# A change to a kernel

A Trainium2 kernel in raw Bass. Each change is traced through the code before it is run; then its result is given, and at the end why.

## The inputs

From the reference program:

~~~python
kernel_name = 'mk_adaln_d1_jaxref_r8_2cc42c'
~~~

The reference program's inputs, by name, type and shape:

~~~text
L0_attn_x: float32 [4, 512, 128]
L0_attn_Wq: float32 [128, 128]
L0_attn_bq: float32 [128]
L0_attn_Wk: float32 [128, 128]
L0_attn_bk: float32 [128]
L0_attn_Wv: float32 [128, 128]
L0_attn_bv: float32 [128]
L0_attn_Wo: float32 [128, 128]
L0_attn_bo: float32 [128]
L0_ffn_Wm: float32 [128, 128]
L0_ffn_bm: float32 [128]
L0_ffn_expert_emb: float32 [16, 16]
L0_ffn_W1: float32 [16, 16, 64]
L0_ffn_b1: float32 [16, 64]
L0_ffn_W2: float32 [16, 64, 16]
L0_ffn_b2: float32 [16, 16]
L0_ffn_Wo: float32 [128, 128]
L0_ffn_bo: float32 [128]
L0_c: float32 [4, 128]
L0_wmod: float32 [128, 768]
~~~

## The kernel

This version passes the check below. Parts that the changes do not touch are left out, as marked.

~~~python
from contextlib import ExitStack
import numpy as np
import concourse.bass as bass
from concourse import mybir
ALU = mybir.AluOpType
ACT = mybir.ActivationFunctionType
AX = mybir.AxisListType
BF16 = mybir.dt.bfloat16
F32 = mybir.dt.float32
P = 128
NB, T, D = 4, 512, 128
TT = T // P
NH, HS = 16, 8
NR = HS // 2
NP = NH // 2
BLK = 64
NS = T // BLK
NG = 2
GP = NP // NG
VW = P // GP
FH, FD, NE, FI = 8, 16, 16, 64
# ... lines 22 to 29 left out
PARTS_R = (0, 1, 2, 0, 1, 0)
# ... lines 31 to 43 left out
LN_LINKS, ROPE_LINKS, SHIFT_LINKS, NORM_LINKS, SPLIT_LINKS, ROUTE_LINKS = 7, 4, 4, 2, 3, (0, 5, 10, 14)
# ... lines 45 to 59 left out
STEPS = [(2 * q + hp, half) for q in range(FH // 4) for half in range(2) for hp in range(2)]
EH = NEP // 2
UNITS = NG * NU + len(STEPS) * EH
RING = 8
CONSUMED = NG * NSS + 2 * len(STEPS)
GMS = 2 * FH
HALVES = 2 * len(STEPS)
MAXIMA = [[("max", g, u) for u in range(len(MAX_UNITS))] for g in range(NG)]
MAXIMA = MAXIMA[0] + MAXIMA[1][:6] + [("mT", 0)] + MAXIMA[1][6:] + [("mT", 1)]
CHUNKS = {}
for t in range(2, HALVES + 1):
    CHUNKS[t] = MAXIMA[(len(MAXIMA) - 1) * (t - 2) // (HALVES - 1):(len(MAXIMA) - 1) * (t - 1) // (HALVES - 1)]
CHUNKS[HALVES + 1] = MAXIMA[-1:]
CB0_AT = HALVES - 2
CB0_LATE, CB1_EARLY = HALVES - 1, HALVES - 1
# ... lines 75 to 77 left out
UNITS0 = [[("max", g, u) for u in range(len(MAX_UNITS))] for g in range(NG)]
# ... lines 79 to 81 left out
def slots():
    order = [("early", k) for k in range(2)]
    late = []
    for g in range(NG):
        for i in range(NSS):
            order += [(part, g, u) for u in range(NU) if SCORE_UNITS[u][0] == i and (g or u >= EARLY) for part in ("half", "scores")]
# ... lines 88 to 91 left out
def columns_of(slot):
    if slot[0] == "early":
        return EARLY * T
    if slot[0] in ("half", "scores"):
# ... lines 96 to 107 left out
def opening():
    def ahead(uses):
        return [("second", use) for use in uses]
    parts = [PREPARE + ["v"] + ahead(PREPARE), ALONE]
    parts += [[use if phase == "first" else (phase, use) for uses in WOVEN.values() for phase, use in uses]]
    parts[2] += ahead(["v", ("oT", 0), ("oT", 1)])
    parts += [ahead(LEFT[:-2]), ahead(LEFT[-2:])]
# ... lines 115 to 128 left out
for t in range(2, HALVES + 2):
    MIDDLE += ["cb0"] * (t == CB0_AT) + CHUNKS[t]
MIDDLE += ["cb1", "fo"]
MISC = {("first", 0): OPENING, ("loop", 0): MIDDLE, ("loop", 1): MIDDLE,
# ... lines 133 to 137 left out
for phase, uses in MISC.items():
# ... lines 139 to 141 left out
SOFT, EXPERT = NG * NU, len(STEPS) * EH
CONSUMER = {"softmax": [u // NU * NSS + SCORE_UNITS[u % NU][0] for u in range(SOFT)],
            "experts": [2 * (u // EH) + 1 for u in range(EXPERT)]}
GROUPS = {"softmax": NG * NSS, "experts": 2 * len(STEPS)}
assert SOFT % 2 == 0 and EXPERT % 2 == 0
def softmax_at(m, turn=None):
    if turn is None and m == 0:
        return 0, 0, None
    b = m - 1 if turn is None else turn
    return UNITS * b + SOFT, CONSUMED * b + GROUPS["softmax"], "experts"
def experts_at(b, last=False):
    if last:
        return UNITS * b + SOFT, CONSUMED * b + GROUPS["softmax"], "experts"
    return UNITS * b + 2 * SOFT, CONSUMED * b + 2 * GROUPS["softmax"], "softmax"
# ... lines 156 to 159 left out
K_BLOCKS = [(c, a, j) for c, j in enumerate(PARTS_R) for a in range(2)]
STACKED = {"k_dense": 16 * NC, "q_block0": 16 * len(Q_BLOCKS[0]), "q_block1": 16 * len(Q_BLOCKS[1]), "q_dense": 16 * NC, "k_block": 32 * NC}
FROM_SCALAR = 3
ENDS = [("", slice(0, T // 2), slice(0, TT // 2)), ("+", slice(T // 2, T), slice(TT // 2, TT))]
CREDIT = {
    "misc_read": 2, "ring_read": 2, "nm_ready": NG,
    "k_dense_stacked": STACKED["k_dense"], "q_block0_stacked": 0, "q_block1_stacked": STACKED["q_block1"], "q_dense_stacked": STACKED["q_dense"],
    "k_block_stacked": 0, "shift_stacked0": 96,
    "shift_stacked1": 96, "t_stacked": 16 * NC, "gm_ready0": GMS // 2, "gm_ready1": GMS // 2, "biased": GMS // 2, "stored": 16,
}
def build(nc, x, pack_a, pack_b, pack_c, w1_rows, shift_ones, out):
    with ExitStack() as ctx:
        def sb(name, shape, dt=F32):
            return ctx.enter_context(nc.sbuf_tensor(name, shape, dt))
        big = ctx.enter_context(nc.psum_tensor("big", [P, 4, T], F32))
# ... lines 175 to 184 left out
        xs = sb("xs", [P, NB, TT, D])
# ... lines 186 to 188 left out
        minus_half = sb("minus_half", [P, TT])
# ... lines 190 to 201 left out
        stats = sb("stats", [P, 2, TT, 6])
        mean = sb("mean", [P, 2, TT])
        var = sb("var", [P, 2, TT])
        rpow = sb("rpow", [P, 2, TT])
        rtmp = sb("rtmp", [P, 2, TT])
        rstd = sb("rstd", [P, 2, TT])
        xn = sb("xn", [P, TT, D])
# ... lines 209 to 218 left out
        mx = sb("mx", [P, NG, GP, NS])
        nm = sb("nm", [GP * NS, NG, 3, P], BF16)
        nmr = sb("nmr", [GP * NS, P])
        ring = sb("ring", [P, RING, 2 * T])
        osb = sb("osb", [P, T])
        rden = sb("rden", [P, NG, TT * GP, 2])
        y = sb("y", [P, TT, NG, GP, 2, HS])
        yT = sb("yT", [P, T])
        xb = sb("xb", [P, TT, D])
        x1 = sb("x1", [P, TT, D])
        x1b = sb("x1b", [P, TT, D])
# ... lines 230 to 233 left out
        lg = sb("lg", [P, TT * FH, NE])
        ex = sb("ex", [P, TT * FH, NE])
        first = sb("first", [P, TT * FH, NE])
        second = sb("second", [P, TT * FH, NE])
        top = sb("top", [P, TT * FH])
        tot = sb("tot", [P, TT * FH])
        rtot = sb("rtot", [P, TT * FH])
# ... lines 241 to 249 left out
        osum_of = [t.rearrange("p (t h) e -> p t (h e)", t=TT) for t in lg_of]
# ... lines 251 to 261 left out
        w1p = gm[:, 6, :].bitcast(BF16)
        s = {n: ctx.enter_context(nc.semaphore(n)) for n in (
            "a_loaded", "b_loaded", "c_loaded", "x0_loaded", "x1_loaded", "x_loaded", "w1_loaded", "ones_loaded",
            "nought_ready", "zeroed", "cleared", "k_block_cleared", "spare_cleared", "mod_linked", "marks", "tabled", "shapes_ready", "exp_ready", "abs_ready", "sil_ready", "mod_ready",
            "gates_filled", "setup_link", "modb_ready", "w1_ready", "summed", "rows_cleared", "tokens_one",
            "var_ready", "pow_ready", "xn_ready", "out_gates", "w1_rounded", "w1_less", "expert_gates", "xb_ready", "x1b_ready",
            "misc_filled", "misc_read", "ring_filled", "ring_read", "consumed", "acc_read",
# ... lines 269 to 275 stand in the diff
            if here[0] in HOSTS:
                host = HOSTS[here[0]]
                return MISC_START[host] + MISC[host].index((here[0], name))
            return MISC_START[here] + MISC[here].index(name)
        def bank(here, name):
            n = use_of(here, name)
            if here[0] in ("first", "second"):
# ... lines 283 to 285 left out
        def wait_bank_free(eng, here, name):
            if here[0] in ("first", "second"):
                before = OPENING_PREVIOUS[use_of(here, name)]
                if before is not None:
                    eng.wait_ge(s["misc_read"], before + 1 + CREDIT["misc_read"])
# ... lines 291 to 294 left out
        def wait_read(eng, here, name):
            eng.wait_ge(s["misc_read"], use_of(here, name) + 1 + CREDIT["misc_read"])
        def wait_stacked(eng, stack, b):
            name = f"{stack}_stacked"
            if isinstance(b, int) and b * STACKED[stack] + CREDIT[name] == 0:
                return
            eng.wait_ge(s[name], b * STACKED[stack] + CREDIT[name])
# ... lines 302 to 308 left out
        def wait_softmax_over(eng, m, turn=None):
            if turn is not None:
                wait_consumed(eng, softmax_at(None, turn), GROUPS["softmax"] - 1)
            elif m:
                wait_consumed(eng, softmax_at(m - 1), GROUPS["softmax"] - 1)
# ... lines 314 to 322 left out
        def shift_rows(eng, b, g, halves=range(2)):
            eng.wait_ge(s["nm_ready"], b * NG + g + 1 + CREDIT["nm_ready"])
            for a in halves:
                for j in range(3):
                    r = 3 * a + j
                    eng.dma_start(q_dense_of[b][r:r + 1, GP * g:GP * g + GP, :],
                                  nm[:, g, j, BLK * a:BLK * a + BLK]).then_inc(shift_stacked[g], 16)
# ... lines 330 to 342 left out
        def _(sp):
            xv = x.rearrange("b (t p) d -> p b t d", p=P)
            sp.dma_start(xs[:, 0], xv[:, 0]).then_inc(s["x0_loaded"], 16)
            sp.dma_start(cc[:, :], pack_c).then_inc(s["c_loaded"], 16)
            sp.dma_start(ca[:, :], pack_a).then_inc(s["a_loaded"], 16)
            sp.dma_start(xs[:, 1], xv[:, 1]).then_inc(s["x1_loaded"], 16)
            sp.dma_start(w1f, w1_rows).then_inc(s["w1_loaded"], 16)
            sp.dma_start(cb[:, :], pack_b).then_inc(s["b_loaded"], 16)
            for b in range(2, NB):
                sp.dma_start(xs[:, b], xv[:, b]).then_inc(s["x_loaded"], 16)
            for n in ("k_dense_stacked", "q_block1_stacked", "q_dense_stacked", "shift_stacked0", "shift_stacked1", "t_stacked", "stored"):
                sp.sem_inc(s[n], CREDIT[n])
# ... lines 355 to 375 left out
            def stack_shift(b, groups=range(NG)):
# ... lines 377 to 385 left out
            def spread_weights(here, slots=range(GMS)):
                wait_read(sp, here, "wT")
                for n in slots:
                    h, half = weighted(n)
                    r = 32 * (h // 2) + 2 * (h % 2) + half
                    src = wT[r:r + 29:4, :].unsqueeze(1).to_broadcast([NE // 2, FD, T])
                    sp.dma_start(gm[:, n, :], src).then_inc(w_spread[n], 16)
            def store(here, unit="fo", tiles=slice(0, TT)):
# ... lines 394 to 413 left out
            for b in range(NB - 2):
                here = ("loop", b)
# ... lines 416 to 425 left out
            sp.wait_ge(s["tail_ones"], 1)
# ... lines 427 to 434 left out
            sp.wait_ge(s["stored"], 16 * (NB - 1 + len(ENDS)) + CREDIT["stored"])
        @block.gpsimd
        def _(pool):
# ... lines 438 to 446 left out
            def rsqrt(n, norm):
                pool.wait_ge(s["var_ready"], n + 1)
                pool.tensor_tensor(rpow[:, norm, :], var[:, norm, :], minus_half[:, :], ALU.pow).then_inc(s["pow_ready"], 1)
            rsqrt(0, 0)
# ... lines 451 to 463 left out
            def stack_q(b):
# ... lines 465 to 468 left out
                if b > 1:
                    pool.wait_ge(s["t_stacked"], 16 * NC * (b - 1) + CREDIT["t_stacked"])
# ... lines 471 to 478 left out
            def k_blocks(b, blocks):
                for c, a, j in blocks:
                    block_diagonal(pool, k_block_of[b], c, a, j, 64, "k_block")
            def cut_weights(k):
# ... lines 483 to 486 left out
                pool.tensor_tensor(rounded, w1p, less, ALU.mult).then_inc(s["w1_less"], 1)
# ... lines 488 to 492 left out
            def fold_out(b, here=None):
# ... lines 494 to 496 left out
                pool.tensor_tensor(wog[:, :], B["woT"], gate[:, 0, b, :], ALU.mult).then_inc(ready, 1)
                pool.tensor_tensor(bog[:, :], B["bout"], gate[:, 0, b, :], ALU.mult).then_inc(ready, 1)
                pool.wait_ge(ready, 2 * b + 2)
                pool.tensor_tensor(xb[:, :, :], xs[:, b, :, :],
                                   bog[:, :].unsqueeze(1).to_broadcast([P, TT, D]), ALU.add).then_inc(s["xb_ready"], 1)
            def fold_experts(here):
                b = here[1]
                pool.wait_ge(s["misc_read"], MISC_START[here] + CREDIT["misc_read"])
                ready = s["expert_gates"]
                pool.tensor_tensor(bofg[:, :], B["bof"], gate[:, 1, b, :], ALU.mult).then_inc(ready, 1)
                for k in range(2):
                    pool.tensor_tensor(wofg[:, k, :], wof[:, k, :], gate[:, 1, b, :], ALU.mult).then_inc(ready, 1)
            def add_bias(here):
# ... lines 510 to 512 left out
                pool.tensor_tensor(x1b[:, :, :], x1[:, :, :],
                                   bofg[:, :].unsqueeze(1).to_broadcast([P, TT, D]), ALU.add).then_inc(s["x1b_ready"], 1)
            def experts_out(b, blocks=(), between={}):
                blocks = list(blocks)
                for n in range(1, GMS, 2):
                    pool.wait_ge(w_spread[n], 16 * b + 32)
                    pool.wait_ge(s["gm_ready1"], b * (GMS // 2) + n // 2 + GMS // 2)
                    wait_taken(pool, b, n)
                    pool.tensor_tensor(gm[:, n, :], biased[n // 2 % 2], gm[:, n, :], ALU.mult).then_inc(s["gm_ready1"], 1)
                    k_blocks(b + 2, blocks[:2])
                    del blocks[:2]
                    if n in (7, 9):
# ... lines 525 to 530 stand in the diff
                    pool.tensor_tensor(gm[:, h, :], gm[:, h, :], gm[:, 4 + h, :], ALU.add).then_inc(s["summed"], 1)
                    pool.wait_ge(s["summed"], 4 * b + h + 1)
            pool.sem_inc(s["gm_ready1"], CREDIT["gm_ready1"])
            rsqrt(1, 0)
            stack_q(0)
            rsqrt(2, 0)
            pool.wait_ge(s["ones_loaded"], 16)
# ... lines 538 to 541 left out
            k_blocks(0, K_BLOCKS)
# ... lines 543 to 547 left out
            k_blocks(1, K_BLOCKS)
# ... lines 549 to 561 left out
            pool.wait_ge(s["tokens_one"], 1)
            for b in range(NB - 2):
                here = ("loop", b)
                fold_experts(here)
                rsqrt(2 * b + 3, 1)
                wait_read(pool, here, "lg")
# ... lines 568 to 577 stand in the diff
            wait_read(pool, here, "lg")
            fold_out(NB - 1, here)
            add_bias(here)
            experts_out(NB - 2, between={5: lambda: rsqrt(2 * NB - 1, 1)})
            fold_experts(("last", NB - 1))
            add_bias(("tail", NB - 1))
# ... lines 584 to 586 left out
        def _(act):
            act.sem_inc(s["ring_read"], CREDIT["ring_read"])
            act.sem_inc(s["biased"], CREDIT["biased"])
# ... lines 590 to 594 left out
            act.activation(sil[:, 0, :], C["cT"], ACT.Exp, scale=-1.0).then_inc(s["exp_ready"], 1)
# ... lines 596 to 613 left out
            def transform(kind, phase, u, src, dst, func, scale):
                act.wait_ge(s["ring_filled"], phase[0] + u + 1)
                wait_slot_free(act, kind, phase, u)
                act.activation(dst, src, func, scale=scale).then_inc(s["ring_read"], 1)
            def turn(b, parts=range(3)):
                if 0 in parts:
                    for stack in ("q_block0", "q_block1", "k_block"):
# ... lines 621 to 625 left out
            def softmax(phase, between):
                for u in range(SOFT):
                    if u in between:
                        between[u]()
                    src = big[:, 2 * (u % 2):2 * (u % 2) + 2, :]
                    dst = ring[:, (phase[0] + u) % RING, :].rearrange("p (k w) -> p k w", k=2)
                    transform("softmax", phase, u, src, dst, ACT.Exp, SCALE)
            def take_sums(phase, groups=range(NG)):
# ... lines 634 to 636 left out
            def route(here):
                wait_read(act, here, "lg")
                act.activation(ex[:, :, :], lg_of[here[1]], ACT.Exp).then_inc(s["ex_ready"], 1)
            def load_table(func):
                act.activation(tabled[:, 0:1], minus_half[:, 0:1], func).then_inc(s["tabled"], 1)
            def add_bias(b, phase, n):
                _, half = weighted(n)
                wait_consumed(act, phase, n)
# ... lines 645 to 651 stand in the diff
                    src = big[:, 2 * (u % 2):2 * (u % 2) + 2, :]
                    dst = ring[:, (phase[0] + u) % RING, :].rearrange("p (k w) -> p k w", k=2)
                    if b == NB - 1 and u == EXPERT - 1:
                        for k in range(2):
                            transform("experts", phase, u, src[:, k], dst[:, k], ACT.Gelu, 1.0)
                    else:
                        transform("experts", phase, u, src, dst, ACT.Gelu, 1.0)
# ... lines 659 to 664 stand in the diff
                act.wait_ge(s["tabled"], k)
                load_table(func)
            def tail_route():
                change_table(2 * NB - 2, ACT.Exp)
                route(("tail", NB - 1))
                change_table(2 * NB - 1, ACT.Gelu)
            act.wait_ge(s["shapes_ready"], 1)
            load_table(ACT.Exp)
# ... lines 673 to 681 left out
            turn(1)
            softmax(softmax_at(0), {})
            take_sums(softmax_at(0))
            for b in range(NB - 2):
                softmax(softmax_at(None, b), {
                    TURN_AT[0]: lambda: turn(b + 2, [0]), TURN_AT[1]: lambda: turn(b + 2, [1]),
# ... lines 688 to 695 stand in the diff
            experts(NB - 2, experts_at(NB - 2), {2: lambda: take_sums(softmax_at(NB - 1), [1]), TAIL_ROUTE_AT: tail_route})
            experts(NB - 1, experts_at(NB - 1, last=True))
        @block.vector
        def _(dve):
            for n in ("misc_read", "nm_ready", "gm_ready0"):
                dve.sem_inc(s[n], CREDIT[n])
# ... lines 702 to 709 left out
            def route_links(b, part):
                done = [ROUTE_LINKS[part]]
                def link(ins):
                    done[0] += 1
                    assert done[0] <= ROUTE_LINKS[part + 1]
                    ins.then_inc(s["route_link"], 1)
                    dve.wait_ge(s["route_link"], b * ROUTE_LINKS[-1] + done[0])
# ... lines 717 to 723 left out
            def silu():
# ... lines 725 to 727 left out
                dve.tensor_tensor(sil[:, 2, :], sil[:, 0, :], C["cT"], ALU.mult).then_inc(s["sil_ready"], 1)
# ... lines 729 to 734 left out
            def fold_gates(k):
                dve.wait_ge(s["abs_ready"], 2 * k + 2)
                link(dve.tensor_scalar(graw[k], graw[k], 0.0, 2.0, ALU.is_ge, ALU.mult))
                link(dve.tensor_scalar(gabs[k], gabs[k], 0.25, None, ALU.max))
                link(dve.scalar_tensor_tensor(out=gate[:, k, :, :], in0=graw[k], scalar=-1.0, in1=gabs[k],
                                              op0=ALU.add, op1=ALU.mult))
            def pick_modulation(b, norm):
                dve.tensor_copy(modb[:, norm, :], mod[:, :, b]).then_inc(s["modb_ready"], 1)
            def statistics(src, b, n, norm, link):
                if b or norm:
                    pick_modulation(b, norm)
# ... lines 746 to 751 stand in the diff
                link(dve.scalar_tensor_tensor(out=var[:, norm, :], in0=dev_e, scalar=EPS * D, in1=dev_o,
                                              op0=ALU.add, op1=ALU.add))
                dve.tensor_scalar(mean[:, norm, :], mean[:, norm, :], 0.5, None, ALU.mult)
                link(dve.scalar_tensor_tensor(out=rtmp[:, norm, :], in0=rtmp[:, norm, :], scalar=0.25, in1=rtmp[:, norm, :],
                                              op0=ALU.mult, op1=ALU.mult))
# ... lines 757 to 762 stand in the diff
                link(dve.scalar_tensor_tensor(out=rtmp[:, norm, :], in0=rtmp[:, norm, :], scalar=-0.5, in1=var[:, norm, :],
# ... lines 764 to 773 stand in the diff
                wait_filled(dve, here, unit)
                dve.tensor_scalar(dst[:, :], bank(here, unit), scale, shift, ALU.mult, ALU.add).then_inc(s["misc_read"], 1)
            def cut(src, parts, link, done, halves=(0, 1)):
                if 0 in halves:
                    link(dve.tensor_copy(parts[0][:, :], src))
                    link(dve.tensor_tensor(rest[:, :], src, parts[0][:, :], ALU.subtract))
                if 1 in halves:
                    link(dve.tensor_copy(parts[1][:, :], rest[:, :]))
                    dve.tensor_tensor(parts[2][:, :], rest[:, :], parts[1][:, :], ALU.subtract).then_inc(s[done], 1)
            def rotate(here, b):
                link = links("rope_link", ROPE_LINKS, b)
                wait_filled(dve, here, "ue")
                dve.scalar_tensor_tensor(out=rot[:, :], in0=bank(here, "ue"), scalar=A["be"], in1=A["cos"],
                                         op0=ALU.add, op1=ALU.mult).then_inc(s["misc_read"], 1)
                wait_filled(dve, here, "uo")
                dve.scalar_tensor_tensor(out=rest[:, :], in0=bank(here, "uo"), scalar=A["bd"], in1=A["sin"],
                                         op0=ALU.add, op1=ALU.mult).then_inc(s["misc_read"], 1)
                wait_read(dve, here, "uo")
                link(dve.tensor_tensor(rot[:, :], rot[:, :], rest[:, :], ALU.subtract))
            def cut_rotated(b, half=None):
                if half != 1:
                    for stack in ("k_dense", "q_dense"):
# ... lines 796 to 800 left out
            def values(here, b, turn=None):
                wait_softmax_over(dve, b, turn)
                wait_filled(dve, here, "v")
                src = bank(here, "v").rearrange("q (s p d) -> q s p d", s=NS, p=NP)
                bv = A["bv"].rearrange("q (p a d) -> q p a d", p=NP, a=2)
                for a in range(2):
                    h = slice(BLK * a, BLK * a + BLK)
                    dst = vals[h, :, :, (HS + 1) * a:(HS + 1) * a + HS]
                    ins = dve.tensor_tensor(dst.rearrange("q p s d -> q s p d"), src[h],
                                            bv[h, :, a, :].unsqueeze(1).to_broadcast([BLK, NS, NP, HS]), ALU.add)
                ins.then_inc(s["misc_read"], 1)
            def maximum(here, g, u):
# ... lines 813 to 816 left out
                src = bank(here, unit)[:, 0:n * w].rearrange("p (n w) -> p n w", w=w)
                dve.tensor_reduce(mx[:, g, k:k + n, blk], src, AX.X, ALU.max).then_inc(s["misc_read"], 1)
            def maxima(here, b, uses):
                for use in uses:
                    if use[0] == "max":
                        maximum(here, *use[1:])
                    else:
                        shift(here, b, use[1])
            def shift(here, b, g):
                link = links("shift_link", SHIFT_LINKS, b, g, NG)
# ... lines 827 to 837 stand in the diff
                link = links("norm_link", NORM_LINKS, m, g, NG)
                unit = ("oT", g)
                wait_filled(dve, here, unit)
                rows = bank(here, unit).rearrange("p (k c) -> p k c", c=VW)[:, :, 0:2 * (HS + 1)]
                rows = rows.rearrange("p k (a d) -> p k a d", a=2)
                link(dve.reciprocal(rden[:, g], rows[:, :, :, HS]))
                dve.tensor_tensor(y[:, :, g], rows[:, :, :, 0:HS].rearrange("p (t k) a d -> p t k a d", k=GP),
                                  rden[:, g].rearrange("p (t k) a -> p t k a", k=GP).unsqueeze(4)
                                  .to_broadcast([P, TT, GP, 2, HS]),
                                  ALU.mult).then_inc(s["misc_read"], 1)
            def take_sum(m):
                wait_consumed(dve, softmax_at(m), NG * NSS - 1)
# ... lines 850 to 861 left out
            def tokens(here):
# ... lines 863 to 867 left out
                dve.wait_ge(s["t_stacked"], 16 * NC * b + CREDIT["t_stacked"])
                cut(tf[:, :], tp, link, "tp_ready")
            def route(here, parts=(0, 1, 2)):
                b, n = here[1], TT * FH
# ... lines 872 to 875 left out
                src = bank(here, "lg").rearrange("p (n e) -> p n e", e=NE)
                if 0 in parts:
                    link = route_links(b, 0)
                    wait_filled(dve, here, "lg")
                    link(dve.tensor_reduce(top[:, :], src, AX.X, ALU.max))
                    if here[0] != "tail":
                        dve.wait_ge(s["stored"], 16 * b + CREDIT["stored"])
                    dve.tensor_tensor(lg, src, wide(top), ALU.subtract).then_inc(s["misc_read"], 1)
                    wait_read(dve, here, "lg")
                    link(dve.scalar_tensor_tensor(out=first[:, :, :], in0=lg, scalar=0.0, in1=order,
                                                  op0=ALU.is_equal, op1=ALU.mult))
                    link(dve.tensor_reduce(top[:, :], first[:, :, :], AX.X, ALU.max))
                    link(dve.tensor_tensor(first[:, :, :], first[:, :, :], wide(top), ALU.is_equal))
                    link(dve.scalar_tensor_tensor(out=second[:, :, :], in0=first[:, :, :], scalar=TAKEN,
                                                  in1=lg, op0=ALU.mult, op1=ALU.add))
                if 1 in parts:
# ... lines 892 to 894 left out
                    link(dve.tensor_tensor(second[:, :, :], second[:, :, :], order, ALU.mult))
                    link(dve.tensor_reduce(top[:, :], second[:, :, :], AX.X, ALU.max))
                    link(dve.tensor_tensor(second[:, :, :], second[:, :, :], wide(top), ALU.is_equal))
                if 2 in parts:
# ... lines 899 to 903 left out
                    link(dve.tensor_tensor(first[:, :, :], first[:, :, :], ex[:, :, :], ALU.mult))
                    scattered = second[:, :, :].rearrange("p (q g) c -> p q (g c)", g=2)
                    scattered = scattered.rearrange("p q (e r f) -> p q r f e", r=2, f=2)
                    for r in range(2):
                        ins = dve.tensor_tensor(scattered[:, :, r], first[:, r::2, :].rearrange("p q (f e) -> p q f e", f=2),
                                          rtot[:, r::2].unsqueeze(2).unsqueeze(3).to_broadcast([P, n // 2, 2, NE // 2]), ALU.mult)
# ... lines 910 to 919 left out
            def product(n, half, cols):
                return dve.scalar_tensor_tensor(out=gm[:, n, cols], in0=acc[:, n % 2, cols], scalar=B["b2"][:, half:half + 1],
                                                in1=gm[:, n, cols], op0=ALU.add, op1=ALU.mult)
# ... lines 923 to 927 left out
            def experts_out(here, phase, ahead=False, between={}, cb0_at=CB0_AT):
                b = here[1]
                for n in range(GMS):
                    if n % 2 == 0 or b >= SHARED:
                        _, half = weighted(n)
                        wait_consumed(dve, phase, n)
                        dve.wait_ge(w_spread[n], 16 * b + 32)
                        if here[0] == "last" and n == GMS - 1:
                            for _, cols, _ in ENDS:
                                product(n, half, cols).then_inc(s["gm_ready1"], 1)
                        else:
                            product(n, half, slice(0, T)).then_inc(s[f"gm_ready{n % 2}"], 1)
                    if n + 2 == cb0_at:
                        comb(here, 0)
                    if ahead:
                        maxima(here, b + 2, CHUNKS[n + 2])
                    if n in between:
                        between[n]()
                if here[0] == "last":
                    dve.wait_ge(s["x1b_ready"], b + 1)
                    for part, cols, _ in ENDS:
                        comb(here, 1, part, cols)
                    for part, cols, _ in ENDS:
                        sum_up(here, part, cols)
                    return
                if GMS in between:
                    between[GMS]()
# ... lines 955 to 960 stand in the diff
            dve.wait_ge(s["x0_loaded"], 16)
            norm_link = links("ln_link", 2 * NB * LN_LINKS, 0)
            statistics(xs[:, 0], 0, 0, 0, norm_link)
            silu()
            normalise(xs[:, 0], 0, 0, norm_link)
            modulation()
            pick_modulation(0, 0)
# ... lines 968 to 971 left out
            statistics(xs[:, 1], 1, 1, 0, norm_link)
            rotate(here, 0)
            cut_rotated(0)
            normalise(xs[:, 1], 1, 0, norm_link)
            ones_for_sums()
            values(here, 0)
            modulate(0, hT, ahead, "xT", 1)
            wait_read(dve, ahead, "xT")
            dve.wait_ge(s["x_loaded"], 16 * (NB - 2))
            statistics(xs[:, 2], 2, 2, 0, norm_link)
            rotate(ahead, 1)
# ... lines 983 to 985 left out
            for k, uses in enumerate(WOVEN.values()):
                for phase, use in uses:
                    if phase == "first":
                        maxima(here, 0, [use])
                    else:
                        maxima(ahead, 1, [use])
                if k in FOLD_AT:
                    fold_gates(FOLD_AT.index(k))
                if k == FOLD_AT[-1]:
                    dve.sem_inc(s["gates_filled"], 1)
            values(ahead, 1)
            divide(ahead, 0, 0)
            divide(ahead, 0, 1)
            normalise(xs[:, 2], 2, 0, norm_link)
            maxima(ahead, 1, LEFT)
            for b in range(NB - 2):
                here = ("loop", b)
# ... lines 1003 to 1005 left out
                statistics(x1, b, 2 * b + 3, 1, norm_link)
                rotate(here, b + 2)
                normalise(x1, 2 * b + 3, 1, norm_link)
                cut_rotated(b + 2, 0)
                modulate(1, hT2, here, "x1T", 2 * b + 3)
                cut_rotated(b + 2, 1)
                tokens(here)
                route(here)
# ... lines 1014 to 1026 stand in the diff
            statistics(x1, NB - 2, 2 * NB - 2, 1, norm_link)
            normalise(x1, 2 * NB - 2, 1, norm_link)
            modulate(1, hT2, here, "x1T", 2 * NB - 2)
            tokens(here)
            route(here)
            divide(here, NB - 1, 0)
            divide(here, NB - 1, 1)
            take_weights(here)
            dve.memset(dense0[96:P].rearrange("r h t -> r (h t)").bitcast(F32), BF16_ONES).then_inc(s["tail_ones"], 1)
            tail = ("tail", NB - 1)
            def tail_residual():
                residual(tail)
                statistics(x1, NB - 1, 2 * NB - 1, 1, norm_link)
# ... lines 1040 to 1042 left out
            experts_out(here, experts_at(NB - 2), between={
                0: lambda: turn_output(tail), 2: tail_residual, 5: lambda: normalise(x1, 2 * NB - 1, 1, norm_link),
                7: tail_tokens, 9: lambda: route(tail, [0]), 11: lambda: route(tail, [1]),
                13: lambda: route(tail, [2]), GMS: lambda: take_weights(tail)}, cb0_at=CB0_LATE)
            experts_out(("last", NB - 1), experts_at(NB - 1, last=True))
        @block.tensor
        def _(pe):
# ... lines 1050 to 1065 left out
            def transposed(here, unit, tiles):
                wait_bank_free(pe, here, unit)
                for t, src in enumerate(tiles):
                    ins = pe.transpose(bank(here, unit)[0:P, P * t:P * t + P], src, ident[:, :])
                filled(ins)
            def norm1(here, n):
                pe.wait_ge(s["xn_ready"], n + 1)
                transposed(here, "xT", [xn[:, t, :] for t in range(TT)])
# ... lines 1074 to 1110 left out
            def scores(m, phase, u, halfway=None):
                g = u // NU
                pe.wait_ge(s["ring_read"], phase[0] + u + 1)
                for bank, items in enumerate(SCORE_UNITS[u % NU][1]):
                    dst = big[:, 2 * (u % 2) + bank, :]
                    for j, (k, blk, at) in enumerate(items):
                        p, w = GP * g + k, T - BLK * blk
                        matmul(dst[:, at:at + w], blocks(k_block_of[m], p, blk), q_dense_of[m][:, p, BLK * blk:T], start=(j == 0), stop=False)
                    n, apart = len(items), items[-1][2] or BLK
                    diagonals = dst[:, 0:n * apart].rearrange("p (n w) -> p n w", w=apart)[:, :, 0:BLK]
                    ins = matmul(diagonals, identb[:, :],
                                 earlier_query[:, :].unsqueeze(1).to_broadcast([P, n, BLK]), start=False)
                    if halfway and not bank:
                        halfway()
                ins.then_inc(s["ring_filled"], 1)
            def weigh(m, phase, g, i):
                last = max(u for u in range(NU) if SCORE_UNITS[u][0] == i)
                pe.wait_ge(s["ring_read"], phase[0] + g * NU + last + 1 + CREDIT["ring_read"])
                if g == 0 and i == 0 and m < len(LAST_IN_ACC):
                    pe.wait_ge(s["misc_read"], LAST_IN_ACC[m] + 1 + CREDIT["misc_read"])
                if i == 0 and phase[2]:
                    pe.wait_ge(s["acc_read"], NG * m)
                    wait_taken(pe, m - 1, g - 2)
                for blk in SOFT_STEPS[i]:
                    for k in range(GP):
                        u, at = HOME[k, blk]
                        ins = matmul(acc[VW * k:VW * k + VW, g, BLK * blk:T], vals[:, GP * g + k, blk, :],
                                     ring[:, (phase[0] + g * NU + u) % RING, at:at + T - BLK * blk],
                                     start=(i == 0), stop=(i == NSS - 1))
                ins.then_inc(s["consumed"], 1)
# ... lines 1141 to 1151 stand in the diff
                late = []
                for g in range(NG):
                    if g:
                        pe.wait_ge(shift_stacked[g], 96 * (m + 1) + CREDIT["shift_stacked0"])
                    for i in range(NSS):
                        for u in range(NU):
                            if SCORE_UNITS[u][0] == i and (g or u >= EARLY):
                                scores(m, phase, g * NU + u, between.get(("half", g, u)))
                                if ("scores", g, u) in between:
                                    between["scores", g, u]()
                        late.append((g, i))
                        if len(late) > 2:
                            was = late.pop(0)
                            weigh(m, phase, *was)
                            if ("weigh", *was) in between:
                                between["weigh", *was]()
                        if (g, i) in between:
                            between[g, i]()
                for was in late:
                    weigh(m, phase, *was)
            def turn_output(here):
                transposed(here, "yT", [y[:, t].rearrange("p g k a d -> p (g k a d)") for t in range(TT)])
            def project_out(here):
# ... lines 1175 to 1177 left out
                for t in range(TT):
                    ins = matmul(bank(here, "ao")[:, D * t:D * t + D], yT_of[here[1]][:, P * t:P * t + P], wog[:, :])
                filled(ins)
            def turn_residual(here, n):
                pe.wait_ge(s["xn_ready"], n + 1)
                transposed(here, "x1T", [xn[:, t, :] for t in range(TT)])
# ... lines 1184 to 1187 left out
            def logits(here):
                wait_bank_free(pe, here, "lg")
                wait_read(pe, here, "tT")
                for t in range(TT):
                    ins = matmul(bank(here, "lg")[:, P * t:P * t + P], tf[:, P * t:P * t + P], B["emb"])
                filled(ins)
            def routed(here):
                pe.wait_ge(s["w_ready"], here[1] + 1)
                transposed(here, "wT", [second[:, FH * t:FH * t + FH, :].rearrange("p h e -> p (h e)") for t in range(TT)])
# ... lines 1197 to 1204 left out
            def outputs(b, phase, sums_read, step, k):
# ... lines 1206 to 1209 left out
                pe.wait_ge(s["ring_read"], phase[0] + u0 + EH + CREDIT["ring_read"] + (1 if halved else 0))
# ... lines 1211 to 1237 left out
            def fold(here, part="", tiles=range(TT)):
# ... lines 1239 to 1245 left out
            def wait_tokens(b):
                pe.wait_ge(s["w1_ready"], 1)
                pe.wait_ge(s["tokens_one"], 1)
                pe.wait_ge(s["t_stacked"], 16 * NC * (b + 1) + CREDIT["t_stacked"])
            def experts(here, phase, sums_read, ahead=False, next_sums=None, begun=0, between={}, before_fo=(), cb0_at=CB0_AT):
# ... lines 1251 to 1253 left out
                for t in range(begun, HALVES + 2):
                    step, k = t // 2, t % 2
                    units = CHUNKS[t - 1] if t >= 3 and ahead else []
                    if step < len(STEPS):
                        hidden(b, phase, step, 2 * k)
                    maxima(here, units[:1])
                    if step < len(STEPS):
                        hidden(b, phase, step, 2 * k + 1)
# ... lines 1262 to 1267 stand in the diff
                        values(here)
                    elif t == 1:
                        sums_out(here, next_sums, 1)
                    if t == 2 and begun:
                        outputs(b, phase, sums_read, 0, 0)
                    elif t == 2:
                        if ahead:
# ... lines 1275 to 1282 left out
                    if t in between:
                        between[t]()
                    if t == cb0_at:
                        combine(here, 0, 0)
                    if t == CB1_EARLY and not ahead:
# ... lines 1288 to 1290 left out
                if here[0] == "last":
                    for part, cols, _ in ENDS:
                        combine(here, 1, 1, part, cols)
                    for part, _, tiles in ENDS:
                        fold(here, part, range(tiles.start, tiles.stop))
                    return
# ... lines 1297 to 1304 stand in the diff
                    early_scores(b + 2, softmax_at(None, b + 1), 1)
                if before_fo:
                    before_fo[1]()
                fold(here)
            here = ("first", 0)
            norm1(here, 0)
            pe.wait_ge(s["a_loaded"], 16)
# ... lines 1312 to 1315 left out
            ahead = ("second", 0)
            norm1(ahead, 1)
            project(ahead)
# ... lines 1319 to 1323 left out
            def woven(slot):
                def step():
# ... lines 1326 to 1329 left out
                    maxima(ahead, [use for phase, use in WOVEN[slot] if phase == "second"])
                return step
            for k in range(2):
                early_scores(0, softmax_at(0), k)
                woven(("early", k))()
            softmax(0, softmax_at(0), {slot: woven(slot) for slot in WOVEN})
            values(ahead)
            pe.wait_ge(s["ones_loaded"], 32)
            early_scores(1, softmax_at(1), 0)
            for g in range(NG):
                sums_out(ahead, 0, g)
            maxima(ahead, LEFT[:4])
            early_scores(1, softmax_at(1), 1)
            maxima(ahead, LEFT[4:])
            for b in range(NB - 2):
                here = ("loop", b)
# ... lines 1346 to 1349 left out
                softmax(b + 1, softmax_at(None, b), {
                    ("scores", 0, EARLY): first_links, ("scores", 0, EARLY + 1): lambda: project(here),
                    ("scores", 0, 8): lambda: turn_residual(here, 2 * b + 3),
                    ("scores", 1, 0): lambda: tokens(here), (1, 0): lambda: logits(here),
                    (1, 3): lambda: sums_out(here, b + 1, 0)})
                experts(here, experts_at(b), NG * b + 2 * NG, ahead=True, next_sums=b + 1)
            here = ("late", NB - 2)
            turn_output(here)
            softmax(NB - 1, softmax_at(NB - 1), {
                ("scores", 0, EARLY): lambda: project_out(here), ("scores", 1, 0): lambda: turn_residual(here, 2 * NB - 2),
                (1, 0): lambda: tokens(here), ("scores", 1, 3): lambda: logits(here),
                (1, 3): lambda: sums_out(here, NB - 1, 0)})
            tail, last = ("tail", NB - 1), experts_at(NB - 1, last=True)
# ... lines 1363 to 1373 left out
            experts(here, experts_at(NB - 2), NG * NB, next_sums=NB - 1, between={
# ... lines 1375 to 1377 left out
            experts(("last", NB - 1), last, NG * NB, begun=2)
# ... lines 1379 to 1445 left out
~~~

## The check

Each version is built for the chip and then run in the instruction-level simulator with its race detector on. The run must end, and the outputs must be finite and agree with the reference within bounds. A version can fail by a data race, a semaphore race, a deadlock, NaN or inf, wrong values, a read of memory that it has not written, or a refusal by the build. The simulator fills memory that was never written with NaN and refuses most reads of bytes that still belong to an earlier tile.

## Change 1, to the kernel above

~~~diff
--- before.py
+++ after.py
@@ -269,7 +269,7 @@
             "qk_ready", "qk_turned", "k_dense_stacked", "q_block0_stacked", "q_block1_stacked", "q_dense_stacked", "k_block_stacked", "nm_ready",
             "shift_stacked0", "shift_stacked1", "tp_ready", "t_stacked", "ex_ready", "w_ready",
             "gm_ready0", "gm_ready1", "biased", "stored", "ln_link", "rope_link", "shift_link", "norm_link", "split_link",
-            "route_link", "tail_ones")}
+            "route_link", "tail_ones", "nmr_ready", "nm_rounded")}
         w_spread = [ctx.enter_context(nc.semaphore(f"w_spread{k}")) for k in range(GMS)]
         shift_stacked = [s["shift_stacked0"], s["shift_stacked1"]]
         def use_of(here, name):
@@ -525,6 +525,11 @@
                         sum_halves(b, range(n - 7, n - 5))
                     if n in between:
                         between[n]()
+            def shift_rest(b):
+                pool.wait_ge(s["nmr_ready"], b - 1)
+                pool.tensor_copy(nm[:, 0, 1, :], nmr[:, :]).then_inc(s["nm_rounded"], 1)
+                pool.wait_ge(s["nm_rounded"], b - 1)
+                pool.tensor_tensor(nm[:, 0, 2, :], nmr[:, :], nm[:, 0, 1, :], ALU.subtract).then_inc(s["nm_ready"], 1)
             def sum_halves(b, heads):
                 for h in heads:
                     wait_weighted(pool, b, 4 + h)
@@ -568,10 +573,8 @@
                 fold_out(b + 1, here)
                 add_bias(here)
                 stack_q(b + 2)
-                if b + 3 < NB:
-                    rsqrt(2 * b + 4, 0)
                 stack_k(b + 2, b)
-                experts_out(b, K_BLOCKS)
+                experts_out(b, K_BLOCKS, {9: lambda: shift_rest(b + 2), 11: lambda: rsqrt(2 * b + 4, 0) if b + 3 < NB else None})
             here = ("late", NB - 2)
             fold_experts(here)
             rsqrt(2 * NB - 2, 1)
@@ -645,7 +648,7 @@
                 wait_weighted(act, b, n - 4)
                 act.activation(biased[n // 2 % 2], acc[:, 1, :], ACT.Identity,
                                bias=B["b2"][:, half:half + 1]).then_inc(s["biased"], 1)
-            def experts(b, phase, between={}):
+            def experts(b, phase, between={}, ending=None):
                 for u in range(EXPERT):
                     if u in between:
                         between[u]()
@@ -659,6 +662,8 @@
                     n = u // 2 - 2
                     if b < SHARED and u % 2 and n > 0 and n % 2:
                         add_bias(b, phase, n)
+                if ending:
+                    ending()
                 if b < SHARED:
                     add_bias(b, phase, GMS - 1)
             def change_table(k, func):
@@ -688,8 +693,7 @@
                     TURN_AT[2]: lambda: turn(b + 2, [2]), SUM_AT: lambda: take_sums(softmax_at(None, b), [0]),
                     ROUTE_AT: lambda: route(("loop", b))})
                 change_table(2 * b + 1, ACT.Gelu)
-                experts(b, experts_at(b))
-                change_table(2 * b + 2, ACT.Exp)
+                experts(b, experts_at(b), ending=lambda: change_table(2 * b + 2, ACT.Exp))
             softmax(softmax_at(NB - 1), {SUM_AT: lambda: take_sums(softmax_at(NB - 1), [0]),
                                          ROUTE_AT: lambda: route(("late", NB - 2))})
             change_table(2 * NB - 3, ACT.Gelu)
@@ -746,6 +750,8 @@
                 for t in range(TT):
                     ins = dve.bn_stats(stats[:, norm, t, :], src[:, t, :])
                 link(ins)
+                variance(norm, link)
+            def variance(norm, link):
                 _, mean_e, dev_e, _, mean_o, dev_o = (stats[:, norm, :, k] for k in range(6))
                 link(dve.tensor_tensor(rtmp[:, norm, :], mean_e, mean_o, ALU.subtract))
                 dve.tensor_tensor(mean[:, norm, :], mean_e, mean_o, ALU.add)
@@ -757,6 +763,14 @@
                 dve.scalar_tensor_tensor(out=var[:, norm, :], in0=var[:, norm, :], scalar=1.0 / D, in1=rtmp[:, norm, :],
                                          op0=ALU.mult, op1=ALU.add).then_inc(s["var_ready"], 1)
             def normalise(src, n, norm, link):
+                root(n, norm, link)
+                for t in range(TT):
+                    ins = normal(src, norm, t)
+                ins.then_inc(s["xn_ready"], 1)
+            def normal(src, norm, t):
+                return dve.tensor_scalar(xn[:, t, :], src[:, t, :], mean[:, norm, t:t + 1], rstd[:, norm, t:t + 1],
+                                         ALU.subtract, ALU.mult)
+            def root(n, norm, link):
                 dve.wait_ge(s["var_ready"], n + 1)
                 dve.wait_ge(s["pow_ready"], n + 1)
                 link(dve.tensor_tensor(rtmp[:, norm, :], rpow[:, norm, :], rpow[:, norm, :], ALU.mult))
@@ -764,10 +778,6 @@
                                               op0=ALU.mult, op1=ALU.mult))
                 link(dve.scalar_tensor_tensor(out=rstd[:, norm, :], in0=rtmp[:, norm, :], scalar=1.5, in1=rpow[:, norm, :],
                                               op0=ALU.add, op1=ALU.mult))
-                for t in range(TT):
-                    ins = dve.tensor_scalar(xn[:, t, :], src[:, t, :], mean[:, norm, t:t + 1], rstd[:, norm, t:t + 1],
-                                            ALU.subtract, ALU.mult)
-                ins.then_inc(s["xn_ready"], 1)
             def modulate(norm, dst, here, unit, n):
                 scale, shift = modb[:, norm, 3 * norm + 1:3 * norm + 2], modb[:, norm, 3 * norm:3 * norm + 1]
                 dve.wait_ge(s["modb_ready"], n + 1)
@@ -827,11 +837,17 @@
                 unit = ("mT", g)
                 wait_filled(dve, here, unit)
                 dve.wait_ge(shift_stacked[g], 96 * b + CREDIT["shift_stacked0"])
+                if here[0] == "loop" and g:
+                    dve.wait_ge(s["nm_ready"], b * NG + g + CREDIT["nm_ready"])
                 src = bank(here, unit)[0:GP * NS, 0:P]
                 link(dve.tensor_scalar(nm[:, g, 0, :], src, -1.0, None, ALU.mult))
                 dve.scalar_tensor_tensor(out=nmr[:, :], in0=src, scalar=-1.0, in1=nm[:, g, 0, :],
                                          op0=ALU.mult, op1=ALU.subtract).then_inc(s["misc_read"], 1)
                 wait_read(dve, here, unit)
+                if here[0] == "loop" and g == 0:
+                    dve.sem_inc(s["shift_link"], 1)
+                    dve.sem_inc(s["nmr_ready"], 1)
+                    return
                 link(dve.tensor_copy(nm[:, g, 1, :], nmr[:, :]))
                 dve.tensor_tensor(nm[:, g, 2, :], nmr[:, :], nm[:, g, 1, :], ALU.subtract).then_inc(s["nm_ready"], 1)
             def divide(here, m, g):
@@ -955,6 +971,21 @@
                 comb(here, 1)
                 dve.wait_ge(s["x1b_ready"], b + 1)
                 sum_up(here)
+            def norm_parts(b):
+                src, n = xs[:, b], 2 * b - 2
+                def first_tiles():
+                    pick_modulation(b, 0)
+                    for t in range(2):
+                        dve.bn_stats(stats[:, 0, t, :], src[:, t, :])
+                def last_tiles():
+                    dve.bn_stats(stats[:, 0, 2, :], src[:, 2, :])
+                    norm_link(dve.bn_stats(stats[:, 0, 3, :], src[:, 3, :]))
+                def begin():
+                    root(n, 0, norm_link)
+                    normal(src, 0, 0)
+                return {3: first_tiles, 5: last_tiles, 7: lambda: variance(0, norm_link), 12: begin,
+                        13: lambda: normal(src, 0, 1), 14: lambda: normal(src, 0, 2),
+                        15: lambda: normal(src, 0, 3).then_inc(s["xn_ready"], 1)}
             for k in range(GMS):
                 dve.sem_inc(w_spread[k], 16)
             here, ahead = ("first", 0), ("second", 0)
@@ -1014,13 +1045,9 @@
                 divide(here, b + 1, 0)
                 take_sum(b + 1)
                 take_weights(here)
-                if b + 3 < NB:
-                    statistics(xs[:, b + 3], b + 3, 2 * b + 4, 0, norm_link)
                 values(here, b + 2, b)
                 divide(here, b + 1, 1)
-                if b + 3 < NB:
-                    normalise(xs[:, b + 3], 2 * b + 4, 0, norm_link)
-                experts_out(here, experts_at(b), ahead=True)
+                experts_out(here, experts_at(b), ahead=True, between=norm_parts(b + 3) if b + 3 < NB else {})
             here = ("late", NB - 2)
             turn_output(here)
             residual(here)
@@ -1141,11 +1168,13 @@
             def sums_out(here, m, g):
                 pe.wait_ge(s["acc_read"], NG * m + g + 1)
                 transposed(here, ("oT", g), [sums[g][:, P * t:P * t + P] for t in range(TT)])
+            def wait_scores(m):
+                wait_stacked(pe, "q_dense", m + 1)
+                wait_stacked(pe, "k_block", m + 1)
+                pe.wait_ge(shift_stacked[0], 96 * (m + 1) + CREDIT["shift_stacked0"])
             def early_scores(m, phase, k):
                 if k == 0:
-                    wait_stacked(pe, "q_dense", m + 1)
-                    wait_stacked(pe, "k_block", m + 1)
-                    pe.wait_ge(shift_stacked[0], 96 * (m + 1) + CREDIT["shift_stacked0"])
+                    wait_scores(m)
                 for u in range(EARLY // 2 * k, EARLY // 2 * (k + 1)):
                     scores(m, phase, u)
             def softmax(m, phase, between):
@@ -1262,6 +1291,9 @@
                     maxima(here, units[1:2])
                     if t >= 3:
                         outputs(b, phase, sums_read, step - 1, k)
+                    if t == HALVES and ahead:
+                        wait_scores(b + 2)
+                        scores(b + 2, softmax_at(None, b + 1), 0)
                     maxima(here, units[2:])
                     if t == 1 and ahead:
                         routed(here)
@@ -1297,8 +1329,8 @@
                 if before_fo:
                     before_fo[0]()
                 if ahead:
+                    scores(b + 2, softmax_at(None, b + 1), 1)
                     maxima(here, CHUNKS[HALVES + 1])
-                    early_scores(b + 2, softmax_at(None, b + 1), 0)
                     combine(here, 1, 0)
                 combine(here, 1, 1)
                 if ahead:
~~~

### Trace

1. Hunks in order.
 - Two semaphores, `nmr_ready` and `nm_rounded`.
 - Pool `shift_rest`: reads `nmr`, writes `nm[:,0,1]` and `nm[:,0,2]`, increments `nm_ready`.
 - Pool loop: `rsqrt(2b+4,0)` moves from before `stack_k` to n=11 of `experts_out`; `shift_rest(b+2)` goes at n=9.
 - Scalar: the Exp table change moves before the last `add_bias`.
 - Vector: `statistics`/`normalise` are split into `variance`, `root`, `normal`.
 - Vector `shift`: in the loop with g=0 it returns early; with g=1 it waits on `nm_ready`.
 - Vector `norm_parts`: pieces at n=3, 5, 7, 12 to 15.
 - Tensor: `wait_scores` factored out; score unit 0 moves to t=HALVES, unit 1 to just after the t loop; the old `early_scores(...,0)` goes.

2. New semaphore counts. `shift_rest(b+2)` waits `nmr_ready >= b-1` with its argument b+2: 1 in loop 0, 2 in loop 1. The vector queue gives `dve.sem_inc(s["nmr_ready"], 1)` once per loop, because ("mT",0) occurs once in `MAXIMA`. `nm_rounded` counts 1 and 2 likewise. The counts agree.

3. Is `nmr` complete when pool reads it? The write carries `misc_read`, then `wait_read(dve, here, unit)` holds the queue, and only then comes the `sem_inc`. The sequencer's increment therefore follows completion. `nm[:,0,0]` is complete too, through its `link`. On pool, the copy increments `nm_rounded` and is waited for before the subtract, so its own read-after-write is covered.

4. Can vector overwrite `nmr` while pool reads it? The next writer is shift g=1, which waits `b*NG+g+CREDIT`. For batch 2 that is 4+1+2 = 7. Before loop 0 the value is 2+4 = 6, and pool's increment makes it 7, on the subtract that last reads `nmr`. The wait holds exactly until then. In loop 1 the threshold is 9, from 8.

5. `nm_ready` now has two incrementing engines; can a wait be met by the wrong one? Batch 2: pool gives 7, and vector gives 8 only after waiting for 7. Batch 3: pool's increment needs `nmr_ready` 2. That follows a `misc_read` wait on a vector instruction issued after the one that gave 8. The VectorE queue is strict FIFO, so the increments stay alternating. The DMA rows wait 7, 8, 9, 10 and each value has a single source.

6. Could pool overwrite `nm[:,0,1:]` while an older DMA still reads it? Vector waits `shift_stacked[g] >= 96*b + credit` at the head of `shift`, before `nmr_ready`, and pool inherits that order.

7. The early return skips one `link`. `links("shift_link", SHIFT_LINKS, b, g, NG)` has 4 per batch over two groups, so 2 per group; the body prints two `link` calls. The skipped one is replaced by `dve.sem_inc(s["shift_link"], 1)`, after the first was waited for. Group 1 starts from the right base.

8. Does the split normalisation keep the link count? The old order was link on the last `bn_stats`, then the variance links, then the root links. The new order is the same: `last_tiles` links tile 3, then `variance`, then `root`. Only norm 0 slices of `stats`, `mean`, `rstd` are involved, and no other norm 0 statistic runs between. `norm_parts(3)` gives n = 4, matching `2*b+4` at b=0. In loop 1, b+3 = 4 = NB gives an empty dict and pool's lambda returns None. The sequence 3, 4, 5, 6, 7 of `var_ready` and `pow_ready` stays.

9. `xn` is written later now, up to n=15. The earlier reader, the x1T transposes of n=2b+3, is finished before `modulate(1, ...)` reads their bank. `xn_ready` sits on tile 3, after tiles 0 to 2 on the same FIFO queue. The n=4 transpose has its own wait in `norm1`, whose loop call is in left-out lines.

10. Could pool at n=9 and vector wait on each other? Where does ("mT",0) fall? With U units per group its index is U+6 among 2U+1, over 15 chunks. For U near 22 that is 28 of 45, three per chunk: CHUNKS[11], vector n=9, tensor t=12. `MAX_UNITS` itself is left out. At t=12 tensor issues hidden units 24 and 25, needing Gelu 22 and 23. Scalar's add_bias(9) waits for pool product 5. All of this is behind pool's n=9. Vector n up to 9 needs no pool product of 11 or more. `sum_halves` at n=9 runs before `between[9]`, so the sums for `combine(0)` do not wait for the shift.

11. Vector n=12 `root` waits for `pow_ready` 5, from pool after product 11. That needs biased 11, which scalar makes after unit 27 once `consumed` 11 arrives (tensor t=13) and pool product 7 is done. Vector at n=12 has already handled CHUNKS[14], so tensor is well past t=13. `var_ready` came at n=7. No cycle.

12. Tensor at t=16 stops in `wait_scores(b+2)` for `shift_stacked0`, q_dense and k_block. The k blocks are 12, two per odd n, all issued by pool n=11. The g=0 shift follows pool n=9. Outputs up to n=14 are issued before the stop, so pool 11 can be reached. Would the sync queue issue group 0's rows without anything from t=17? Its loop is in left-out lines. The old wait also preceded `fold`, so those rows could not stand behind the store of that batch.

13. Score unit 0 in PSUM: `phase[0]` is UNITS*(b+1)+SOFT, exactly the end of `experts_at(b)` plus EXPERT. `ring_read >= phase[0]+1`, with credit 2, means expert unit 30 was read; it used slot 0, the slot being written. Hidden unit 31 was issued at t=15, so `ring_filled` order holds. Unit 1 waits for Gelu 31, which needs no later output. Scores write no `ring` slot, so outputs 15 is untouched.

14. Do units 0 and 1 replace `early_scores(...,0)` exactly? That covers range(EARLY//2), and the later call covers the rest. This is exact for EARLY = 4; its definition is left out. No printed line contradicts it.

15. Scalar: `add_bias` uses Identity after the Exp table is loaded. The Trainium skill's ScalarE page says cheap functions such as identity appear in every set. Scalar waits for nothing new, so Pool's product 15 still arrives.

16. Pool's new operands are SBUF only (`nm`, `nmr`); the Trainium skill's PSUM page bars pool from PSUM, and none is used.

17. Weighing: the riskiest new access is vector's group 1 write of `nmr` against pool's read, closed by the `nm_ready` wait at 7 and 9. The next is the t=16 stop, which the printed dependencies let through. What stays open is EARLY and the sync queue's loop, neither printed. The forecast is a pass.

Verdict before the run: it passes the check (chance of passing: 77 in 100).

### Result

The version passed the check. It also gave the right result on a Trainium2 chip.

## Why change 1 passed

A near version deadlocked:

~~~text
DeadlockException: Deadlock detected!
simulate(): machine quiescent with 14 timeline(s) still parked — deadlock:
  Core 0: DVE waits for an instruction of its own.
  Core 0: DVE is stuck at I-2219 (TensorScalarPtr, kernel.py:844): shift_link (Sem163) is 10 and must be >= 11. DVE I-2221 (TensorCopy, kernel.py:850) would add 1, but comes 1 instruction after this wait, on the same engine; 3 more instructions would add to it.
  Core 0: PL is stuck at I-579 (TensorTensor, kernel.py:506): misc_read (Sem138) is 162 and must be >= 165. DVE I-2219 (TensorScalarPtr, kernel.py:8
~~~

From that version to this one:

~~~diff
--- before.py
+++ after.py
@@ -846,4 +846,5 @@
                 wait_read(dve, here, unit)
                 if here[0] == "loop" and g == 0:
+                    dve.sem_inc(s["shift_link"], 1)
                     dve.sem_inc(s["nmr_ready"], 1)
                     return
~~~

The place most easily broken is the early return in `shift` for the loop's group 0. It leaves out the second `link`, the one on `dve.tensor_copy(nm[:, g, 1, :], nmr[:, :])`, while the counts in `links("shift_link", SHIFT_LINKS, b, g, NG)` stay fixed: 4 per batch, 2 per group. Pool does that copy now and increments `nm_rounded` instead. `dve.sem_inc(s["shift_link"], 1)` replaces the lost step.

The near version lacked only that line, and its message fits. Batches 0 and 1 give 8. Batch 2's group 0 gives one more, 9. Group 1's first `link` makes 10, but its base is 10 and the wait asks for 11: "shift_link (Sem163) is 10 and must be >= 11". The next increment is the copy behind that wait on the same queue, hence "DVE waits for an instruction of its own". Pool's wait on `misc_read` 165 from 162 is a consequence: I-2219 is likely the `nmr` write, and "mT", "cb1" and "fo" are the three reads missing.

The rule is the code's own: a wait with a fixed running count needs every earlier increment. With the line, group 1 starts at 10. The shared `nmr` is kept by the wait `b * NG + g + CREDIT["nm_ready"]`, which is 7 for batch 2 and 9 for batch 3; pool's subtract supplies each. Running without that wait: not run.

The trace in hindsight. The forecast was right. Step 7 decided it: 2 links per group, one skipped, one replaced. The near run confirms that count, 10 against 11. Steps 4 and 5 close the other real risk with 7 and 9 on `nm_ready`; these recount correctly. 

Several steps rested on unseen lines or a guess: step 7 on the body of `links`, step 10 on U near 22, step 9 on the loop's `norm1` call, step 12 on the sync queue's loop, step 14 on EARLY = 4. The pass shows that the sync loop does not hang the tensor stop, and that the chosen score units fit. It does not print U or EARLY.

To carry over. When a change skips or moves to another engine an instruction that increments a running-count semaphore, recount that semaphore up to the next wait on the old queue, and check that any buffer shared between groups gets a wait on the new reader.
